# A change to a kernel

A Trainium2 kernel in raw Bass. Each change is traced through the code before it is run; then its result is given, and at the end why.

## The inputs

From the reference program:

~~~python
kernel_name = 'mk_audio_tower_d2_tok_audfeat256_r4_16f496'
~~~

The reference program's inputs, by name, type and shape:

~~~text
x: float32 [64, 375, 16]
L0_tok_W: float32 [64, 256]
L0_tok_b: float32 [64]
L0_tok_gamma: float32 [64]
L0_tok_beta: float32 [64]
L0_attn_Wq: float32 [64, 64]
L0_attn_bq: float32 [64]
L0_attn_Wk: float32 [64, 64]
L0_attn_bk: float32 [64]
L0_attn_Wv: float32 [64, 64]
L0_attn_bv: float32 [64]
L0_attn_Wl: float32 [64, 64]
L0_attn_bl: float32 [64]
L0_attn_gamma: float32 [64]
L0_attn_beta: float32 [64]
L0_ffn_router_w: float32 [32, 64]
L0_ffn_router_b: float32 [32]
L0_ffn_W1: float32 [32, 64, 16]
L0_ffn_b1: float32 [32, 16]
L0_ffn_W2: float32 [32, 16, 64]
L0_ffn_b2: float32 [32, 64]
L1_attn_kw1: float32 [64, 64]
L1_attn_kb1: float32 [64]
L1_attn_kw2: float32 [32, 64]
L1_attn_kb2: float32 [32]
L1_attn_qw1: float32 [64, 64]
L1_attn_qb1: float32 [64]
L1_attn_qw2: float32 [32, 64]
L1_attn_qb2: float32 [32]
L1_attn_vw: float32 [64, 64]
L1_attn_vb: float32 [64]
L1_ffn_sW1: float32 [64, 64]
L1_ffn_sb1: float32 [64]
L1_ffn_sW2: float32 [64, 128]
L1_ffn_sb2: float32 [128]
L1_ffn_sW3: float32 [128, 64]
L1_ffn_sb3: float32 [64]
L1_ffn_eW1: float32 [4, 64, 128]
L1_ffn_eb1: float32 [4, 128]
L1_ffn_eW2: float32 [4, 128, 64]
L1_ffn_eb2: float32 [4, 64]
L1_ffn_eW3: float32 [4, 64, 64]
L1_ffn_eb3: float32 [4, 64]
L1_ffn_gW: float32 [64, 4]
L1_ffn_gb: float32 [4]
~~~

## The kernel

This version passes the check below. Parts that the changes do not touch are left out, as marked.

~~~python
from contextlib import ExitStack
import numpy as np
import concourse.bass as bass
from concourse import mybir
B, SEQ, FEAT = 64, 375, 16
PATCH, STRIDE, D = 16, 8, 64
TOK = (SEQ - PATCH) // STRIDE + 1
BLOCKS = TOK + PATCH // STRIDE - 1
P = 128
HALVES = P // D
HB = B // HALVES
CHUNKS = 4
CB = HB // CHUNKS
CW = CB * TOK
PADW = CW + D - TOK
CJ = CB // 2
TT = 60
NT = CW // (2 * TT)
NE, NH = 32, 16
MT = NE * NH // P
KP = 32
SH1, SH2, EH1, EH2, EX = 64, 128, 128, 64, 4
BANKS = 8
BIG = 2.0 ** 100
EPS = 1e-5
PI = float(np.float32(np.pi))
F32 = mybir.dt.float32
F32R = mybir.dt.float32r
BF16 = mybir.dt.bfloat16
ALU = mybir.AluOpType
ACT = mybir.ActivationFunctionType
LN_EXP = "natural_log_exp_and_others"
AX = mybir.AxisListType
PACK = [
    ("tokW", PATCH * FEAT), ("center", P), ("tokb", 1), ("tokg", 1), ("tokbeta", 1),
    ("mean", P), ("Wq", P), ("Wk", P), ("Wv", P), ("Wl", P), ("bq", 1), ("bk", 1), ("bv", 1), ("bl", 1),
    ("bng", 1), ("bnb", 1), ("avg", P), ("ident", P),
    ("router", HALVES * NE), ("routerb", HALVES * NE), ("one", D), ("rank", HALVES * NE),
    ("W1", MT * P), ("M1", HALVES * MT * P), ("W2", MT * D), ("B2", P),
    ("kw1", P), ("qw1", P), ("kw2", P), ("qw2", P), ("vw", P), ("vb", CB * D), ("causal", TOK),
    ("kb1", 1), ("qb1", 1), ("kb2", 1), ("qb2", 1), ("fold", 1), ("sbias", 1),
    ("gW", HALVES * EX), ("gb", HALVES * EX), ("grank", HALVES * EX),
    ("sW1", P), ("sW2", HALVES * P), ("sW3", D), ("eW1", EX * P), ("eW2", EX * D),
    ("eW3", 2 * D), ("eB3", P), ("gsel", HALVES * 2 * P),
    ("sb1", 1), ("sb2", 1), ("sb3", 1), ("eb1", EX), ("eb2", 2),
]
COL, WIDTH = {}, dict(PACK)
_at = 0
for _n, _w in PACK:
    COL[_n] = _at
    _at += _w
PACKW = _at
CUT1 = COL["mean"]
CUT2 = COL["router"]
HID_ACT, HID_DVE = (0, 1, 3, 5, 6), (2, 4, 7)
GT_AT, GATES_IN = 3, ((), (0, 1), (2,), (3,))
E1_ACT = ((0, 1, 3, 4, 5, 7), (0, 2, 4, 6), (0, 2, 4, 6), (0, 2, 4, 6))
BN_AFTER = 2
OH_AT = 4
AHEAD = 2
def live(c):
    return 0 <= c < CHUNKS
def psum_plan():
    plan, uses, release, count = {}, [0] * BANKS, [0] * BANKS, 0
    def fill(tile, hold=8):
        nonlocal count
        b = release.index(min(release))
        plan[tile] = (b, uses[b])
        uses[b] += 1
        release[b] = count + hold
        count += 1
    fill("setup", 1)
    for s in range(CHUNKS + 9):
        for tile, behind, hold in (("tok", 0, 12), ("var0", 1, 4), ("cen1", 2, 12), ("var1", 3, 4), ("q", 4, 4),
                                   ("k", 4, 5), ("s", 5, 7), ("v", 5, 5), ("pta", 7, 5), ("ptb", 7, 5),
                                   ("pv", 8, 5), ("wl", 9, 5)):
            if live(s - behind):
                fill((tile, s - behind), hold)
    for c in range(CHUNKS):
        if c == BN_AFTER:
            fill("bn1", 4)
        fill(("cen2", c), 12)
    for s in range(CHUNKS + 4):
        for tile, behind, hold in (("var2", 1, 3), ("lg", 4, 3)):
            if live(s - behind):
                fill((tile, s - behind), hold)
    for c in range(CHUNKS + 5):
        if live(c):
            for i in range(HALVES * MT):
                if c == 0 and i == 0:
                    fill(("oh", 0), 3)
                fill(("hid", c, i))
                if i == OH_AT and live(c + 1):
                    fill(("oh", c + 1), 5)
        if live(c - 1):
            fill(("moe", c - 1), 6)
        if live(c - 2):
# ... lines 98 to 109 left out
        for tile, behind, hold in (("st", 0, 4), ("ret", 1, 4), ("cen4", 2, 9), ("var4", 3, 3), ("s1", 4, 4)):
# ... lines 111 to 128 left out
def audio_tower_kernel(nc, xblk, wpack, out):
    plan = psum_plan()
    each = range(CHUNKS)
    with ExitStack() as ctx:
        def sb(name, *free, dt=F32):
            return ctx.enter_context(nc.sbuf_tensor(name, [P, *free], dt))
        def sem(name):
            return ctx.enter_context(nc.semaphore(name))
        bank = [ctx.enter_context(nc.psum_tensor(f"bank{i}", [P, 512], F32)) for i in range(BANKS)]
        filled = [sem(f"filled{i}") for i in range(BANKS)]
        drained = [sem(f"drained{i}") for i in range(BANKS)]
        GT = CHUNKS * NT * HALVES
        W = sb("W", PACKW)
        X = sb("X", CHUNKS, HALVES, CB, BLOCKS)
        tokW = sb("tokW_centred", 2 * D + 1)
# ... lines 144 to 151 left out
        diag = sb("diag", CHUNKS, CB, HALVES, TOK)
# ... lines 153 to 158 left out
        stats = sb("stats", CHUNKS, 6)
        bn = sb("bn", 12)
        h01 = sb("h01", CHUNKS, CW)
# ... lines 162 to 184 left out
        at, hl, x3 = z, q, x2
        xh, xl = (t[:, :, 0:CW].bitcast(F32R) for t in (e, q))
        lg = z[:, :, :].rearrange("p c n -> p (c n)")[:, 0:CHUNKS * NT * HALVES * NE].rearrange(
            "p (c g e) -> p c g e", c=CHUNKS, e=NE)
# ... lines 189 to 192 left out
        h1, h2 = (spent[:, i * CHUNKS * CW:(i + 1) * CHUNKS * CW].rearrange("p (c n) -> p c n", n=CW) for i in range(2))
        h3, x4, s1, s2, ohT, gT, res = h1, x1, z, (h0, h01), routeT, routeT, h2
        ge = pT[:, :, :, :, :].rearrange("p c b h t -> p (c b h t)").rearrange("p (u i n) -> p u i n", u=2, i=4)
        e2 = diag[:, :, :, :, :].rearrange("p c b h t -> p (c b h t)").rearrange("p (u i n) -> p u i n", u=2, i=4)
        def w(name, lo=0, n=None, rows=slice(0, P)):
            n = WIDTH[name] if n is None else n
            return W[rows, COL[name] + lo:COL[name] + lo + n]
        x_loaded = [sem(f"x_loaded{c}") for c in each]
        w_loaded = [sem(f"w_loaded{i}") for i in range(3)]
        out_stored = sem("out_stored")
        CONSTANTS = 9
        constants = sem("constants")
        sq_ready = [sem(f"sq_ready{i}") for i in range(5)]
        ln_ready = [sem(f"ln_ready{i}") for i in range(5)]
        rstd_ready = [sem(f"rstd_ready{i}") for i in range(5)]
        h0_ready, h01_ready, h1_ready = sem("h0_ready"), sem("h01_ready"), sem("h1_ready")
        max_ready, e_ready, sum_ready = sem("max_ready"), sem("e_ready"), sem("sum_ready")
        inv_ready = sem("inv_ready")
        p_ready = [sem(f"p{i}_ready") for i in range(2)]
        stats_ready, bn_step, bn_rstd, y_ready = (sem(n) for n in ("stats_ready", "bn_step", "bn_rstd", "y_ready"))
        route_step, oh_ready = sem("route_step"), sem("oh_ready")
        k_folded, q_folded, kf_ready, qf_ready = (sem(n) for n in ("k_folded", "q_folded", "kf_ready", "qf_ready"))
        weights_split, SPLITS1, SPLITS = sem("weights_split"), 7, 13
        xh_ready, xl_ready = sem("xh_ready"), sem("xl_ready")
        split_moved = [sem(f"split_moved{c}") for c in each]
        gate_step, gate_exp, gp_ready = sem("gate_step"), sem("gate_exp"), sem("gp_ready")
        def ps(tile, rows=slice(0, P), n=CW):
            return bank[plan[tile][0]][rows, 0:n]
        def claim(pe, tile):
            b, use = plan[tile]
            if use:
                pe.wait_ge(drained[b], use)
        def full(tile):
            return filled[plan[tile][0]]
        def arrived(eng, tile):
            b, use = plan[tile]
            eng.wait_ge(filled[b], use + 1)
        def free(tile):
            return drained[plan[tile][0]]
        def evacuated(eng, tile):
            b, use = plan[tile]
            eng.wait_ge(drained[b], use + 1)
        half = [slice(D * h, D * h + D) for h in range(HALVES)]
        block = ctx.enter_context(nc.Block())
        @block.sync
        def _(sp):
            sp.dma_start(W[:, 0:CUT1], wpack[:, 0:CUT1]).then_inc(w_loaded[0], 16)
            sp.dma_start(W[:, CUT1:CUT2], wpack[:, CUT1:CUT2]).then_inc(w_loaded[1], 16)
            for c in range(1, CHUNKS):
                sp.dma_start(X[:, c], xblk[:, c]).then_inc(x_loaded[c], 16)
            sp.dma_start(W[:, CUT2:PACKW], wpack[:, CUT2:PACKW]).then_inc(w_loaded[2], 16)
            for r in range(2):
                for c in each:
                    n = CHUNKS * r + c
# ... lines 247 to 258 left out
        def _(pe):
            mm = nc.tensor.matmul
            def centre(i, src, c):
                t = (f"cen{i}", c)
                claim(pe, t)
                mm(ps(t), w("center"), src[:, c, 0:CW], start=True, stop=True).then_inc(full(t), 1)
            def variance(i, c):
                pe.wait_ge(sq_ready[i], c + 1)
                t = (f"var{i}", c)
                claim(pe, t)
                mm(ps(t), w("mean"), sq[:, c, :], start=True, stop=True).then_inc(full(t), 1)
            def values(t, x, weight):
                claim(pe, t)
                c = t[1]
                for b in range(CB):
                    j, s = b // 2, b % 2
                    last = mm(bank[plan[t][0]][half[s], j * P:j * P + P], x[:, c, b * TOK:b * TOK + D],
                              w(weight), start=True, stop=True)
                last.then_inc(full(t), 1)
            def products(t, stationary, diagonal):
                claim(pe, t)
                c = t[1]
                for b in range(CB):
                    j, s = b // 2, b % 2
                    last = mm(bank[plan[t][0]][half[s], 2 * j * TOK:2 * (j + 1) * TOK],
                              stationary[:, c, b * TOK:b * TOK + D], diagonal[:, c, b, :, :], start=True, stop=True)
                last.then_inc(full(t), 1)
            def weighted_values(t, pairs):
                claim(pe, t)
                c = t[1]
                for j in range(CJ):
                    for h in range(HALVES):
                        last = mm(bank[plan[t][0]][half[h], 2 * j * TOK:2 * (j + 1) * TOK],
                                  v[:, c, j, h, :], pairs[:, c, HALVES * j + h, :, :], start=True, stop=True)
                last.then_inc(full(t), 1)
            pe.wait_ge(w_loaded[0], 16)
            for i in range(2):
                mm(bank[0][:, i * D:i * D + D], w("tokW", i * P, P, half[0]), w("center", 0, D, half[0]),
                   start=True, stop=True)
            mm(bank[0][:, 2 * D:2 * D + 1], w("center"), w("tokb"), start=True, stop=True).then_inc(full("setup"), 1)
            evacuated(pe, "setup")
            for s in range(CHUNKS + 9):
                if live(s):
                    pe.wait_ge(x_loaded[s], 16)
                    claim(pe, ("tok", s))
                    for i in range(2):
                        for h in range(HALVES):
                            last = mm(ps(("tok", s), half[h]), tokW[:, i * D:i * D + D], X[:, s, h, :, i:i + TOK],
                                      start=(i == 0), stop=(i == 1))
                    last.then_inc(full(("tok", s)), 1)
                if live(s - 1):
                    pe.wait_ge(w_loaded[1], 16)
                    variance(0, s - 1)
                if live(s - 2):
                    pe.wait_ge(h0_ready, s - 1)
                    centre(1, h0, s - 2)
                if live(s - 3):
                    variance(1, s - 3)
                if live(s - 4):
# ... lines 318 to 320 left out
                    for n, wn in (("q", "Wq"), ("k", "Wk")):
                        claim(pe, (n, c))
                        mm(ps((n, c)), w(wn), x1[:, c, 0:CW], start=True, stop=True).then_inc(full((n, c)), 1)
                if live(s - 5):
                    c = s - 5
                    pe.wait_ge(constants, CONSTANTS)
                    evacuated(pe, ("q", c))
                    evacuated(pe, ("k", c))
                    products(("s", c), q, diag)
                    values(("v", c), x1, "Wv")
                if live(s - 7):
# ... lines 332 to 334 left out
                    for j, n in enumerate(("pta", "ptb")):
                        claim(pe, (n, c))
                        for i in range(4):
                            g = 4 * j + i
                            last = nc.tensor.transpose(bank[plan[(n, c)][0]][:, i * P:i * P + P],
                                                       twice[:, c, g].rearrange("p i m -> p (i m)"), w("ident"))
                        last.then_inc(full((n, c)), 1)
                if live(s - 8):
                    c = s - 8
                    for n in ("v", "pta", "ptb"):
                        evacuated(pe, (n, c))
                    weighted_values(("pv", c), pT)
                if live(s - 9):
                    c = s - 9
                    evacuated(pe, ("pv", c))
                    claim(pe, ("wl", c))
                    mm(ps(("wl", c)), w("Wl"), at[:, c, :], start=True, stop=True).then_inc(full(("wl", c)), 1)
            for c in each:
                if c == BN_AFTER:
                    pe.wait_ge(bn_step, 1)
                    claim(pe, "bn1")
                    mm(ps("bn1", n=2), w("avg"), bn[:, 0:2], start=True, stop=True).then_inc(full("bn1"), 1)
                pe.wait_ge(h01_ready, c + 1)
                claim(pe, ("cen2", c))
                mm(ps(("cen2", c)), w("center"), h01[:, c, :], start=True, stop=False)
            for s in range(CHUNKS + 4):
                if live(s):
                    pe.wait_ge(y_ready, s + 1)
                    mm(ps(("cen2", s)), w("center"), hl[:, s, 0:CW], start=False, stop=True).then_inc(full(("cen2", s)), 1)
                if live(s - 1):
                    variance(2, s - 1)
                if live(s - 4):
                    t, c = ("lg", s - 4), s - 4
                    pe.wait_ge(w_loaded[2], 16)
                    evacuated(pe, ("cen2", c))
                    claim(pe, t)
                    for r in range(2):
                        mm(ps(t, half[r], NT * HALVES * NE).rearrange("p (u g) -> p u g", u=NT), w("one"),
                           w("routerb").rearrange("p (o g) -> p o g", o=1).broadcast_to([P, NT, HALVES * NE]),
                           start=True, stop=False)
                    for i in range(2 * NT):
                        u, r = i // 2, i % 2
                        last = mm(bank[plan[t][0]][half[r], u * HALVES * NE:(u + 1) * HALVES * NE],
                                  x2[:, c, i * TT:i * TT + D], w("router"), start=False, stop=(i >= 2 * NT - 2))
                    last.then_inc(full(t), 1)
            def one_hot_rows(c):
                t = ("oh", c)
                pe.wait_ge(oh_ready, c + 1)
                claim(pe, t)
                for u in range(NT):
                    for r in range(2):
                        last = mm(bank[plan[t][0]][half[r], 2 * u * TT:2 * (u + 1) * TT], onehot[:, c % 2, u, :],
                                  ident_b[:, :].rearrange("p (s t) -> p s t", s=2)[:, :, 0:TT], start=True, stop=True)
                last.then_inc(full(t), 1)
            def hidden(c, i):
                t = ("hid", c, i)
                claim(pe, t)
                for r in range(2):
                    mm(ps(t), w1s[:, r, i % MT, :], xs[:, i // MT, c, :], start=(r == 0), stop=False)
            def hidden_own(c, i):
                t = ("hid", c, i)
                mm(ps(t), m1s[:, i, :], ohT[:, c, :], start=False, stop=True).then_inc(full(t), 1)
            for c in range(CHUNKS + 5):
                if live(c):
# ... lines 399 to 411 left out
                if live(c - 1):
# ... lines 413 to 415 left out
                    for m in range(MT):
                        for h in range(HALVES):
                            evacuated(pe, ("hid", c - 1, h * MT + m))
                            last = mm(ps(t, half[h]), w("W2", m * D, D), hid[:, (c - 1) % 2, h * MT + m, :],
                               start=False, stop=(m == MT - 1))
                    last.then_inc(full(t), 1)
                if live(c - 2):
                    evacuated(pe, ("moe", c - 2))
# ... lines 424 to 474 left out
            for c in range(CHUNKS + 1):
# ... lines 476 to 494 left out
                if c:
                    evacuated(pe, ("gt", c - 1))
                    for i in range(4):
# ... lines 498 to 500 left out
                        for j in range(2):
                            x = 2 * pair + j
                            evacuated(pe, ("e1", c - 1, h * EX + x))
                            last = mm(ps(t, half[j]), w("eW2", x * D, D), hid[:, (c - 1) % 2, h * EX + x, :],
                                      start=True, stop=True)
                        last.then_inc(full(t), 1)
                        t = ("g", c - 1, i)
                        claim(pe, t)
                        mm(ps(t), gsel[:, i, :], gT[:, c - 1, :], start=True, stop=True).then_inc(full(t), 1)
                    t = ("fin", c - 1)
                    claim(pe, t)
# ... lines 512 to 516 left out
                    for pair in range(2):
                        for h in range(HALVES):
                            evacuated(pe, ("g", c - 1, 2 * h + pair))
                            last = mm(ps(t, half[h]), w("eW3", pair * D, D), ge[:, (c - 1) % 2, 2 * h + pair, :],
                                      start=False, stop=(pair == 1))
                    last.then_inc(full(t), 1)
        @block.scalar
        def _(act):
            f = nc.scalar.activation
            def square(i, tile, c, bias=0.0):
                arrived(act, (tile, c))
                f(sq[:, c, :], ps((tile, c)), ACT.Square, bias=bias).then_inc(sq_ready[i], 1)
            def log_variance(i, c):
                t = (f"var{i}", c)
                arrived(act, t)
                f(lnv[:, c, :], ps(t), ACT.Ln, bias=eps[:, 0:1]).then_inc(free(t), 1)
            def deviation(i, c):
                evacuated(act, (f"var{i}", c))
                f(rstd[:, c, :], lnv[:, c, :], ACT.Exp, scale=-0.5).then_inc(rstd_ready[i], 1)
            def split_hi(x, tile, c):
                evacuated(act, (tile, c))
                f(xh[:, c, :], x[:, c, 0:CW], ACT.Copy).then_inc(xh_ready, 1)
            act.dma_start(X[:, 0], xblk[:, 0]).then_inc(x_loaded[0], 16)
            act.preload_act_table_set(LN_EXP)
            act.wait_ge(constants, 1)
            evacuated(act, "setup")
            for s in range(CHUNKS + 9):
# ... lines 544 to 548 left out
                    deviation(0, s - 1)
                if live(s - 2):
                    square(1, "cen1", s - 2)
                if live(s - 3):
                    log_variance(1, s - 3)
                if live(s - 3):
                    deviation(1, s - 3)
                if live(s - 4):
                    c = s - 4
                    act.wait_ge(w_loaded[1], 16)
                    arrived(act, ("q", c))
                    f(q[:, c, 0:CW], ps(("q", c)), ACT.Identity, bias=w("bq")).then_inc(free(("q", c)), 1)
                if live(s - 5):
                    c = s - 5
                    evacuated(act, ("s", c))
                    f(e[:, c, 0:CW], e[:, c, 0:CW], ACT.Exp, scale=1.0 / D).then_inc(e_ready, 1)
                    arrived(act, ("v", c))
                    f(v[:, c].rearrange("p j h d -> p (j h d)"), ps(("v", c), n=CB * D), ACT.Copy)\
                        .then_inc(free(("v", c)), 1)
                if live(s - 7):
                    c = s - 7
                    arrived(act, ("pta", c))
                    for r in range(2):
                        rows = slice(D * r, D * r + TOK)
                        last = f(pT[rows, c, 0:4, r, :],
                                 bank[plan[("pta", c)][0]][rows, :].rearrange("p (g s n) -> p g s n", s=2, n=D)[:, :, r, 0:TOK],
                                 ACT.Copy)
                    last.then_inc(free(("pta", c)), 1)
                if live(s - 9):
                    c = s - 9
                    arrived(act, ("wl", c))
                    f(hl[:, c, 0:CW], ps(("wl", c)), ACT.Identity, bias=w("bl")).then_inc(free(("wl", c)), 1)
            act.wait_ge(bn_step, 4)
            f(bn[:, 5:6], bank[plan["bn1"][0]][:, 1:2], ACT.Ln, bias=bn[:, 4:5]).then_inc(free("bn1"), 1)
            evacuated(act, "bn1")
            f(bn[:, 6:7], bn[:, 5:6], ACT.Exp, scale=-0.5).then_inc(bn_rstd, 1)
            act.wait_ge(bn_step, 6)
            act.wait_ge(stats_ready, CHUNKS)
            for c in each:
                f(hl[:, c, 0:CW], hl[:, c, 0:CW], ACT.Relu, bias=bn[:, 8:9], scale=bn[:, 7:8]).then_inc(y_ready, 1)
            for s in range(CHUNKS + 4):
                if live(s):
                    square(2, "cen2", s)
                if live(s - 1):
                    log_variance(2, s - 1)
                    deviation(2, s - 1)
                if live(s - 3):
                    split_hi(x2, "cen2", s - 3)
                if live(s - 4):
                    c = s - 4
                    arrived(act, ("lg", c))
                    f(lg[:, c].rearrange("p g e -> p (g e)"), ps(("lg", c), n=NT * HALVES * NE), ACT.Copy)\
                        .then_inc(free(("lg", c)), 1)
            def route_rows(c):
                t = ("oh", c)
                arrived(act, t)
                f(ohT[:, c, :], ps(t), ACT.Copy).then_inc(free(t), 1)
# ... lines 606 to 622 left out
            for c in each:
                for n, dst in (("k1", k1), ("q1", q1)):
                    arrived(act, (n, c))
                    f(dst[:, c, 0:CW], ps((n, c)), ACT.Tanh, bias=w(n[0] + "b1")).then_inc(free((n, c)), 1)
            for c in each:
                for n, dst in (("k2", kf), ("q2", qf)):
                    arrived(act, (n, c))
                    f(dst[:, c, 0:CW], ps((n, c)), ACT.Tanh, bias=w(n[0] + "b2")).then_inc(free((n, c)), 1)
            act.preload_act_table(ACT.Sin)
            for c in each:
                act.wait_ge(k_folded, c + 1)
                f(kf[:, c, 0:CW], kf[:, c, 0:CW], ACT.Sin, bias=w("sbias"), scale=PI).then_inc(kf_ready, 1)
                act.wait_ge(q_folded, c + 1)
                for h in range(HALVES):
# ... lines 637 to 679 left out
        def _(pool):
# ... lines 681 to 700 left out
            def split_lo(x, c, count):
                pool.wait_ge(xh_ready, count)
                pool.tensor_tensor(xl[:, c, :], x[:, c, 0:CW], xh[:, c, :], ALU.subtract).then_inc(xl_ready, 1)
            for name, dst in (("W1", w1s), ("M1", m1s[:, :, :].rearrange("p i m -> p (i m)")), ("B2", b2s[:, :]),
                              ("ident", ident_r), ("gsel", gsel), ("eW1", e1s), ("eB3", b3s)):
# ... lines 706 to 721 left out
                else:
# ... lines 723 to 726 left out
                    pool.wait_ge(weights_split, n)
                    pool.tensor_tensor(lo, src, hi, ALU.subtract).then_inc(weights_split, 1)
                    n += 1
                pool.wait_ge(weights_split, n)
# ... lines 731 to 734 left out
        def _(dve):
            tt, ts, stt = nc.vector.tensor_tensor, nc.vector.tensor_scalar, nc.vector.scalar_tensor_tensor
            def across(column, n):
                return column.rearrange("p (g o) -> p g o", o=1).broadcast_to([column.shape[0], column.shape[1], n])
            def normalise(i, dst, c):
                dve.wait_ge(rstd_ready[i], c + 1)
                t = (f"cen{i}", c)
                tt(dst[:, c, 0:CW], ps(t), rstd[:, c, :], ALU.mult).then_inc(free(t), 1)
            arrived(dve, "setup")
            nc.vector.tensor_copy(tokW[:, :], bank[0][:, 0:2 * D + 1]).then_inc(free("setup"), 1)
            evacuated(dve, "setup")
            for s in range(CHUNKS + 10):
                if live(s - 1):
                    c = s - 1
                    dve.wait_ge(rstd_ready[0], c + 1)
                    t = ("tok", c)
                    stt(out=z[:, c, :], in0=ps(t), scalar=tokW[:, 2 * D:2 * D + 1], in1=rstd[:, c, :],
                        op0=ALU.add, op1=ALU.mult).then_inc(free(t), 1)
                    evacuated(dve, t)
                    ts(h0[:, c, :], z[:, c, :], w("tokg"), w("tokbeta"), ALU.mult, ALU.add).then_inc(h0_ready, 1)
                if live(s - 3):
                    normalise(1, x1, s - 3)
                if live(s - 4):
                    c = s - 4
                    dve.wait_ge(w_loaded[1], 16)
                    dve.wait_ge(constants, CONSTANTS)
                    arrived(dve, ("k", c))
                    for h in range(HALVES):
                        last = ts(diag[half[h], c, :, h, :], ps(("k", c), half[h]).rearrange("p (b t) -> p b t", t=TOK),
                                  w("bk", rows=half[h]), None, ALU.add)
                    last.then_inc(free(("k", c)), 1)
                if live(s - 5):
                    c = s - 5
                    arrived(dve, ("s", c))
                    scores = ps(("s", c)).rearrange("p (b m) -> p b m", b=CB)
                    nc.vector.reduce_max(mx[:, c, :], scores, AX.X).then_inc(max_ready, 1)
                    dve.wait_ge(max_ready, c + 1)
                    tt(e[:, c, 0:CW].rearrange("p (b m) -> p b m", b=CB), scores, across(mx[:, c, :], TOK),
                       ALU.subtract).then_inc(free(("s", c)), 1)
                if live(s - 6):
                    c = s - 6
                    ec = e[:, c, 0:CW].rearrange("p (b m) -> p b m", b=CB)
                    dve.wait_ge(e_ready, c + 1)
                    nc.vector.reduce_sum(rsum[:, c, :], ec, AX.X).then_inc(sum_ready, 1)
                    dve.wait_ge(sum_ready, c + 1)
                    nc.vector.reciprocal(rinv[:, c, :], rsum[:, c, :]).then_inc(inv_ready, 1)
                    dve.wait_ge(inv_ready, c + 1)
                    tt(twice[:, c, :, 0, 0:TOK], ec, across(rinv[:, c, :], TOK), ALU.mult).then_inc(p_ready[0], 1)
                if live(s - 7):
                    c = s - 7
                    arrived(dve, ("ptb", c))
                    for r in range(2):
                        rows = slice(D * r, D * r + TOK)
                        last = nc.vector.tensor_copy(
                            pT[rows, c, 4:8, r, :],
                            bank[plan[("ptb", c)][0]][rows, :].rearrange("p (g s n) -> p g s n", s=2, n=D)[:, :, r, 0:TOK])
                    last.then_inc(free(("ptb", c)), 1)
                if live(s - 8):
                    c = s - 8
                    arrived(dve, ("pv", c))
                    ts(at[:, c, :], ps(("pv", c)), w("bv"), None, ALU.add).then_inc(free(("pv", c)), 1)
                if live(s - 9):
                    c = s - 9
                    evacuated(dve, ("wl", c))
                    nc.vector.bn_stats(stats[:, c, :], hl[:, c, 0:CW]).then_inc(stats_ready, 1)
            dve.wait_ge(stats_ready, CHUNKS)
            nc.vector.bn_aggr(bn[:, 0:2], stats[:, :, :]).then_inc(bn_step, 1)
            arrived(dve, "bn1")
            mean = bank[plan["bn1"][0]][:, 0:1]
            tt(bn[:, 3:4], bn[:, 0:1], mean, ALU.subtract).then_inc(bn_step, 1)
            ts(bn[:, 2:3], mean, -1.0, None, ALU.mult).then_inc(bn_step, 1)
            dve.wait_ge(bn_step, 2)
            stt(out=bn[:, 4:5], in0=bn[:, 3:4], scalar=bn[:, 3:4], in1=eps[:, 0:1], op0=ALU.mult, op1=ALU.add)\
                .then_inc(bn_step, 1)
            dve.wait_ge(bn_rstd, 1)
            tt(bn[:, 7:8], bn[:, 6:7], w("bng"), ALU.mult).then_inc(bn_step, 1)
            dve.wait_ge(bn_step, 5)
            stt(out=bn[:, 8:9], in0=bn[:, 2:3], scalar=bn[:, 7:8], in1=w("bnb"), op0=ALU.mult, op1=ALU.add)\
                .then_inc(bn_step, 1)
            for c in each:
                dve.wait_ge(y_ready, c + 1)
                dve.wait_ge(h01_ready, c + 1)
                tt(h1[:, c, :], h01[:, c, :], hl[:, c, 0:CW], ALU.add).then_inc(h1_ready, 1)
            for c in each:
                normalise(2, x2, c)
            def route(c):
                n = c * 4
                b = c % 2
                evacuated(dve, ("lg", c))
                nc.vector.reduce_max(lmx[:, b, :], lg[:, c], AX.X).then_inc(route_step, 1)
                dve.wait_ge(route_step, n + 1)
                tt(first[:, b], lg[:, c], across(lmx[:, b, :], NE), ALU.is_equal).then_inc(route_step, 1)
                dve.wait_ge(route_step, n + 2)
                by_tile = first[:, b].rearrange("p (u h) e -> p u (h e)", u=NT)
                tt(by_tile, by_tile, w("rank").rearrange("p (o g) -> p o g", o=1).broadcast_to([P, NT, HALVES * NE]),
                   ALU.mult).then_inc(route_step, 1)
                dve.wait_ge(route_step, n + 3)
                nc.vector.reduce_max(lmx[:, b, :], first[:, b], AX.X).then_inc(route_step, 1)
                dve.wait_ge(route_step, n + 4)
                if c >= 2:
# ... lines 835 to 839 left out
            for c in range(CHUNKS + 4):
                if live(c):
                    if c >= 2:
                        arrived(dve, ("moe", c - 2))
                    for i in HID_DVE:
                        t = ("hid", c, i)
                        arrived(dve, t)
                        ts(hid[:, c % 2, i, :], ps(t), 0.0, None, ALU.max).then_inc(free(t), 1)
                    if live(c + 2):
                        route(c + 2)
                if live(c - 1):
                    t = ("moe", c - 1)
                    arrived(dve, t)
                    stt(out=h2[:, c - 1, :], in0=ps(t), scalar=0.0, in1=h1[:, c - 1, :],
                        op0=ALU.max, op1=ALU.add).then_inc(free(t), 1)
                if live(c - 3):
                    normalise(3, x3, c - 3)
            def layer1_values(c):
                t = ("v3", c)
                arrived(dve, t)
                tt(v[:, c].rearrange("p j h d -> p (j h d)"), ps(t, n=CB * D), w("vb"), ALU.add).then_inc(free(t), 1)
            layer1_values(0)
            for c in each:
                for n, folded, dst in (("k2", k_folded, kf), ("q2", q_folded, qf)):
                    evacuated(dve, (n, c))
                    stt(out=dst[:, c, 0:CW], in0=dst[:, c, 0:CW], scalar=w("fold"), in1=dst[:, c, 0:CW],
                        op0=ALU.mult, op1=ALU.min).then_inc(folded, 1)
            for c in range(1, CHUNKS):
                layer1_values(c)
# ... lines 869 to 885 left out
            G = slice(0, P)
# ... lines 887 to 917 left out
            dve.wait_ge(gate_step, 13)
            tt(gc[G], gc[G], rank, ALU.mult).then_inc(gate_step, 1)
            dve.wait_ge(gate_step, 14)
            nc.vector.reduce_max(gs[G, 3, :], gc[G], AX.X).then_inc(gate_step, 1)
            dve.wait_ge(gate_step, 15)
            tt(gm2[G], gc[G], across(gs[G, 3, :], EX), ALU.is_equal).then_inc(gate_step, 1)
            tt(gs[G, 4, :], gs[G, 1, :], gs[G, 0, :], ALU.subtract).then_inc(gate_step, 1)
            dve.wait_ge(gate_exp, 2)
            ts(gs[G, 6, :], gs[G, 5, :], 1.0, None, ALU.add).then_inc(gate_step, 1)
            dve.wait_ge(gate_step, 18)
            nc.vector.reciprocal(gs[G, 2, :], gs[G, 6, :]).then_inc(gate_step, 1)
            dve.wait_ge(gate_step, 19)
            tt(gs[G, 7, :], gs[G, 5, :], gs[G, 2, :], ALU.mult).then_inc(gate_step, 1)
            tt(gm1[G], gm1[G], across(gs[G, 2, :], EX), ALU.mult).then_inc(gate_step, 1)
            dve.wait_ge(gate_step, 20)
            tt(gm2[G], gm2[G], across(gs[G, 7, :], EX), ALU.mult).then_inc(gate_step, 1)
            dve.wait_ge(gate_step, 22)
            tt(gsum[G], gm1[G], gm2[G], ALU.add).then_inc(gate_step, 1)
            dve.wait_ge(gate_step, 23)
            gates = gsum[:, :, :].rearrange("p (t h) e -> p t (h e)", h=HALVES)
            hi, lo = (gp[:, :, :, i * HALVES * EX:(i + 1) * HALVES * EX].rearrange("p c u g -> p (c u) g") for i in range(2))
            nc.vector.tensor_copy(hi, gates).then_inc(gate_step, 1)
            dve.wait_ge(gate_step, 24)
            tt(lo, gates, hi, ALU.subtract).then_inc(gp_ready, 1)
            for c in range(CHUNKS + 1):
                if c < CHUNKS:
                    if c >= 2:
                        arrived(dve, ("e2", c - 2, 3))
                    for i in range(HALVES * EX):
# ... lines 947 to 951 left out
                        if i == 5 and c:
                            t = ("gt", c)
                            arrived(dve, t)
                            nc.vector.tensor_copy(gT[:, c, :], ps(t)).then_inc(free(t), 1)
                if c:
                    for i in range(4):
                        t = ("g", c - 1, i)
                        arrived(dve, t)
                        evacuated(dve, ("e2", c - 1, i))
                        tt(ge[:, (c - 1) % 2, i, :], ps(t), e2[:, (c - 1) % 2, i, :], ALU.mult).then_inc(free(t), 1)
                    t = ("fin", c - 1)
                    arrived(dve, t)
                    stt(out=res[:, c - 1, :], in0=ps(t), scalar=w("sb3"), in1=h3[:, c - 1, :],
                        op0=ALU.add, op1=ALU.add).then_inc(free(t), 1)
def pack_weights(a):
    pack = np.zeros((P, PACKW), np.float32)
    def put(name, block, row=0, lo=0):
        pack[row:row + block.shape[0], COL[name] + lo:COL[name] + lo + block.shape[1]] = block
    def both(name, block):
        for h in range(HALVES):
            put(name, block, D * h, block.shape[1] * h)
    def column(name, vec, lo=0):
        for r in range(0, P, len(vec)):
            put(name, vec[:, None], r, lo)
    eye = np.eye(D, dtype=np.float32)
    ones = np.ones((D, D), np.float32)
    put("tokW", a["L0_tok_W"])
    both("center", eye - np.float32(1.0 / D) * ones)
    both("mean", np.float32(1.0 / D) * ones)
    column("tokb", a["L0_tok_b"])
    column("tokg", a["L0_tok_gamma"])
    column("tokbeta", a["L0_tok_beta"])
    for n in "qkvl":
        both("W" + n, a["L0_attn_W" + n])
        column("b" + n, a["L0_attn_b" + n])
    column("bng", a["L0_attn_gamma"])
    column("bnb", a["L0_attn_beta"])
    pack[:, COL["avg"]:COL["avg"] + P] = np.tile(np.float32(0.5) * eye, (2, 2))
    put("ident", np.eye(P, dtype=np.float32))
    both("router", a["L0_ffn_router_w"].T)
    put("routerb", np.tile(a["L0_ffn_router_b"], (P, HALVES)))
    put("one", np.ones((1, D), np.float32))
    put("rank", np.tile(np.arange(NE, 0, -1, dtype=np.float32), (P, HALVES)))
# ... lines 995 to 1005 left out
    for n in "kq":
        both(n + "w1", a[f"L1_attn_{n}w1"].T)
        both(n + "w2", np.tile(a[f"L1_attn_{n}w2"].T, (1, 2)))
# ... lines 1009 to 1011 left out
    put("vb", np.tile(a["L1_attn_vb"], (P, CB)))
# ... lines 1013 to 1018 left out
    put("gb", np.tile(a["L1_ffn_gb"], (P, HALVES)))
    put("grank", np.tile(np.arange(EX, 0, -1, dtype=np.float32), (P, HALVES)))
# ... lines 1021 to 1040 left out
def kernel(**inputs):
# ... lines 1042 to 1047 left out
    args = [nc.dram_tensor(n, v.shape, F32, kind="ExternalInput").ap() for n, v in arrays.items()]
    out = nc.dram_tensor("out", (P, CHUNKS, CW), F32, kind="ExternalOutput").ap()
# ... lines 1050 to 1054 left out
~~~

## The check

Each version is built for the chip and then run in the instruction-level simulator with its race detector on. The run must end, and the outputs must be finite and agree with the reference within bounds. A version can fail by a data race, a semaphore race, a deadlock, NaN or inf, wrong values, a read of memory that it has not written, or a refusal by the build. The simulator fills memory that was never written with NaN and refuses most reads of bytes that still belong to an earlier tile.

## Change 1, to the kernel above

~~~diff
--- before.py
+++ after.py
@@ -32,7 +32,7 @@
 LN_EXP = "natural_log_exp_and_others"
 AX = mybir.AxisListType
 PACK = [
-    ("tokW", PATCH * FEAT), ("center", P), ("tokb", 1), ("tokg", 1), ("tokbeta", 1),
+    ("tokW", P), ("center", P), ("tokb", 1), ("tokg", 1), ("tokbeta", 1),
     ("mean", P), ("Wq", P), ("Wk", P), ("Wv", P), ("Wl", P), ("bq", 1), ("bk", 1), ("bv", 1), ("bl", 1),
     ("bng", 1), ("bnb", 1), ("avg", P), ("ident", P),
     ("router", HALVES * NE), ("routerb", HALVES * NE), ("one", D), ("rank", HALVES * NE),
@@ -55,18 +55,22 @@
 HID_ACT, HID_DVE = (0, 1, 3, 5, 6), (2, 4, 7)
 GT_AT, GATES_IN = 3, ((), (0, 1), (2,), (3,))
 E1_ACT = ((0, 1, 3, 4, 5, 7), (0, 2, 4, 6), (0, 2, 4, 6), (0, 2, 4, 6))
-BN_AFTER = 2
+RELU_ACT = 2
+BN_AFTER = 1
 OH_AT = 4
 AHEAD = 2
 def live(c):
     return 0 <= c < CHUNKS
 def psum_plan():
-    plan, uses, release, count = {}, [0] * BANKS, [0] * BANKS, 0
+    plan, uses, drains, release, count = {}, [0] * BANKS, [0] * BANKS, [0] * BANKS, 0
+    readers = {"k": 2, "wl": 2}
     def fill(tile, hold=8):
         nonlocal count
         b = release.index(min(release))
-        plan[tile] = (b, uses[b])
+        after = drains[b] + readers.get(tile[0], 1)
+        plan[tile] = (b, uses[b], drains[b], after)
         uses[b] += 1
+        drains[b] = after
         release[b] = count + hold
         count += 1
     fill("setup", 1)
@@ -76,13 +80,13 @@
                                    ("pv", 8, 5), ("wl", 9, 5)):
             if live(s - behind):
                 fill((tile, s - behind), hold)
-    for c in range(CHUNKS):
+    for c in range(RELU_ACT):
         if c == BN_AFTER:
             fill("bn1", 4)
         fill(("cen2", c), 12)
     for s in range(CHUNKS + 4):
-        for tile, behind, hold in (("var2", 1, 3), ("lg", 4, 3)):
-            if live(s - behind):
+        for tile, behind, hold in (("cen2", 0, 10), ("var2", 1, 3), ("lg", 4, 3)):
+            if live(s - behind) and not (tile == "cen2" and s < RELU_ACT):
                 fill((tile, s - behind), hold)
     for c in range(CHUNKS + 5):
         if live(c):
@@ -205,11 +209,11 @@
         sq_ready = [sem(f"sq_ready{i}") for i in range(5)]
         ln_ready = [sem(f"ln_ready{i}") for i in range(5)]
         rstd_ready = [sem(f"rstd_ready{i}") for i in range(5)]
-        h0_ready, h01_ready, h1_ready = sem("h0_ready"), sem("h01_ready"), sem("h1_ready")
+        y_step, h0_ready, h01_ready, h1_ready = sem("y_step"), sem("h0_ready"), sem("h01_ready"), sem("h1_ready")
         max_ready, e_ready, sum_ready = sem("max_ready"), sem("e_ready"), sem("sum_ready")
         inv_ready = sem("inv_ready")
         p_ready = [sem(f"p{i}_ready") for i in range(2)]
-        stats_ready, bn_step, bn_rstd, y_ready = (sem(n) for n in ("stats_ready", "bn_step", "bn_rstd", "y_ready"))
+        bn_step, bn_rstd, y_ready = (sem(n) for n in ("bn_step", "bn_rstd", "y_ready"))
         route_step, oh_ready = sem("route_step"), sem("oh_ready")
         k_folded, q_folded, kf_ready, qf_ready = (sem(n) for n in ("k_folded", "q_folded", "kf_ready", "qf_ready"))
         weights_split, SPLITS1, SPLITS = sem("weights_split"), 7, 13
@@ -219,19 +223,19 @@
         def ps(tile, rows=slice(0, P), n=CW):
             return bank[plan[tile][0]][rows, 0:n]
         def claim(pe, tile):
-            b, use = plan[tile]
+            b, use, before, _ = plan[tile]
             if use:
-                pe.wait_ge(drained[b], use)
+                pe.wait_ge(drained[b], before)
         def full(tile):
             return filled[plan[tile][0]]
         def arrived(eng, tile):
-            b, use = plan[tile]
+            b, use, _, _ = plan[tile]
             eng.wait_ge(filled[b], use + 1)
         def free(tile):
             return drained[plan[tile][0]]
         def evacuated(eng, tile):
-            b, use = plan[tile]
-            eng.wait_ge(drained[b], use + 1)
+            b, _, _, after = plan[tile]
+            eng.wait_ge(drained[b], after)
         half = [slice(D * h, D * h + D) for h in range(HALVES)]
         block = ctx.enter_context(nc.Block())
         @block.sync
@@ -292,9 +296,7 @@
                                   v[:, c, j, h, :], pairs[:, c, HALVES * j + h, :, :], start=True, stop=True)
                 last.then_inc(full(t), 1)
             pe.wait_ge(w_loaded[0], 16)
-            for i in range(2):
-                mm(bank[0][:, i * D:i * D + D], w("tokW", i * P, P, half[0]), w("center", 0, D, half[0]),
-                   start=True, stop=True)
+            mm(bank[0][:, 0:2 * D], w("tokW"), w("center"), start=True, stop=True)
             mm(bank[0][:, 2 * D:2 * D + 1], w("center"), w("tokb"), start=True, stop=True).then_inc(full("setup"), 1)
             evacuated(pe, "setup")
             for s in range(CHUNKS + 9):
@@ -349,7 +351,7 @@
                     evacuated(pe, ("pv", c))
                     claim(pe, ("wl", c))
                     mm(ps(("wl", c)), w("Wl"), at[:, c, :], start=True, stop=True).then_inc(full(("wl", c)), 1)
-            for c in each:
+            for c in range(RELU_ACT):
                 if c == BN_AFTER:
                     pe.wait_ge(bn_step, 1)
                     claim(pe, "bn1")
@@ -359,8 +361,13 @@
                 mm(ps(("cen2", c)), w("center"), h01[:, c, :], start=True, stop=False)
             for s in range(CHUNKS + 4):
                 if live(s):
-                    pe.wait_ge(y_ready, s + 1)
-                    mm(ps(("cen2", s)), w("center"), hl[:, s, 0:CW], start=False, stop=True).then_inc(full(("cen2", s)), 1)
+                    if s < RELU_ACT:
+                        pe.wait_ge(y_ready, s + 1)
+                        mm(ps(("cen2", s)), w("center"), hl[:, s, 0:CW], start=False, stop=True)\
+                            .then_inc(full(("cen2", s)), 1)
+                    else:
+                        pe.wait_ge(h1_ready, s - RELU_ACT + 1)
+                        centre(2, h1, s)
                 if live(s - 1):
                     variance(2, s - 1)
                 if live(s - 4):
@@ -558,6 +565,10 @@
                     act.wait_ge(w_loaded[1], 16)
                     arrived(act, ("q", c))
                     f(q[:, c, 0:CW], ps(("q", c)), ACT.Identity, bias=w("bq")).then_inc(free(("q", c)), 1)
+                    act.wait_ge(constants, CONSTANTS)
+                    arrived(act, ("k", c))
+                    f(diag[half[1], c, :, 1, :], ps(("k", c), half[1]).rearrange("p (b t) -> p b t", t=TOK),
+                      ACT.Identity, bias=w("bk", rows=half[1])).then_inc(free(("k", c)), 1)
                 if live(s - 5):
                     c = s - 5
                     evacuated(act, ("s", c))
@@ -583,8 +594,7 @@
             evacuated(act, "bn1")
             f(bn[:, 6:7], bn[:, 5:6], ACT.Exp, scale=-0.5).then_inc(bn_rstd, 1)
             act.wait_ge(bn_step, 6)
-            act.wait_ge(stats_ready, CHUNKS)
-            for c in each:
+            for c in range(RELU_ACT):
                 f(hl[:, c, 0:CW], hl[:, c, 0:CW], ACT.Relu, bias=bn[:, 8:9], scale=bn[:, 7:8]).then_inc(y_ready, 1)
             for s in range(CHUNKS + 4):
                 if live(s):
@@ -759,10 +769,8 @@
                     dve.wait_ge(w_loaded[1], 16)
                     dve.wait_ge(constants, CONSTANTS)
                     arrived(dve, ("k", c))
-                    for h in range(HALVES):
-                        last = ts(diag[half[h], c, :, h, :], ps(("k", c), half[h]).rearrange("p (b t) -> p b t", t=TOK),
-                                  w("bk", rows=half[h]), None, ALU.add)
-                    last.then_inc(free(("k", c)), 1)
+                    ts(diag[half[0], c, :, 0, :], ps(("k", c), half[0]).rearrange("p (b t) -> p b t", t=TOK),
+                       w("bk", rows=half[0]), None, ALU.add).then_inc(free(("k", c)), 1)
                 if live(s - 5):
                     c = s - 5
                     arrived(dve, ("s", c))
@@ -795,14 +803,15 @@
                     ts(at[:, c, :], ps(("pv", c)), w("bv"), None, ALU.add).then_inc(free(("pv", c)), 1)
                 if live(s - 9):
                     c = s - 9
-                    evacuated(dve, ("wl", c))
-                    nc.vector.bn_stats(stats[:, c, :], hl[:, c, 0:CW]).then_inc(stats_ready, 1)
-            dve.wait_ge(stats_ready, CHUNKS)
+                    arrived(dve, ("wl", c))
+                    nc.vector.bn_stats(stats[:, c, :], ps(("wl", c))).then_inc(free(("wl", c)), 1)
+            for c in each:
+                evacuated(dve, ("wl", c))
             nc.vector.bn_aggr(bn[:, 0:2], stats[:, :, :]).then_inc(bn_step, 1)
             arrived(dve, "bn1")
             mean = bank[plan["bn1"][0]][:, 0:1]
             tt(bn[:, 3:4], bn[:, 0:1], mean, ALU.subtract).then_inc(bn_step, 1)
-            ts(bn[:, 2:3], mean, -1.0, None, ALU.mult).then_inc(bn_step, 1)
+            stt(out=bn[:, 2:3], in0=mean, scalar=-1.0, in1=w("bl"), op0=ALU.mult, op1=ALU.subtract).then_inc(bn_step, 1)
             dve.wait_ge(bn_step, 2)
             stt(out=bn[:, 4:5], in0=bn[:, 3:4], scalar=bn[:, 3:4], in1=eps[:, 0:1], op0=ALU.mult, op1=ALU.add)\
                 .then_inc(bn_step, 1)
@@ -811,7 +820,15 @@
             dve.wait_ge(bn_step, 5)
             stt(out=bn[:, 8:9], in0=bn[:, 2:3], scalar=bn[:, 7:8], in1=w("bnb"), op0=ALU.mult, op1=ALU.add)\
                 .then_inc(bn_step, 1)
-            for c in each:
+            dve.wait_ge(bn_step, 6)
+            for c in range(RELU_ACT, CHUNKS):
+                ts(hl[:, c, 0:CW], hl[:, c, 0:CW], bn[:, 7:8], bn[:, 8:9], ALU.mult, ALU.add).then_inc(y_step, 1)
+            for c in range(RELU_ACT, CHUNKS):
+                dve.wait_ge(y_step, c - RELU_ACT + 1)
+                dve.wait_ge(h01_ready, c + 1)
+                stt(out=h1[:, c, :], in0=hl[:, c, 0:CW], scalar=0.0, in1=h01[:, c, :], op0=ALU.max, op1=ALU.add)\
+                    .then_inc(h1_ready, 1)
+            for c in range(RELU_ACT):
                 dve.wait_ge(y_ready, c + 1)
                 dve.wait_ge(h01_ready, c + 1)
                 tt(h1[:, c, :], h01[:, c, :], hl[:, c, 0:CW], ALU.add).then_inc(h1_ready, 1)
@@ -975,7 +992,8 @@
             put(name, vec[:, None], r, lo)
     eye = np.eye(D, dtype=np.float32)
     ones = np.ones((D, D), np.float32)
-    put("tokW", a["L0_tok_W"])
+    for i in range(2):
+        put("tokW", a["L0_tok_W"][:, i * P:i * P + P], D * i)
     both("center", eye - np.float32(1.0 / D) * ones)
     both("mean", np.float32(1.0 / D) * ones)
     column("tokb", a["L0_tok_b"])
~~~

### Trace

**Step 1, the diff in order.**
- `PACK`: `tokW` goes from 256 columns to 128; later `COL` offsets move down by 128.
- `RELU_ACT = 2`, and `BN_AFTER` goes from 2 to 1.
- `psum_plan`: entries become `(bank, use, before, after)`, with two drains for `k` and `wl`; `cen2` for chunks 2 and 3 moves into the later loop.
- Semaphores: `y_step` is added, `stats_ready` removed.
- `claim`, `arrived` and `evacuated` unpack four fields.
- PE setup: one 128-row matmul replaces two.
- PE `cen2`: chunks 0 and 1 stay accumulated; chunks 2 and 3 use `centre(2, h1, s)`.
- ACT: reads half 1 of the `k` bank into `diag`; Relu for two chunks only.
- DVE: half 0 of `k` only; `bn_stats` reads the `wl` bank; `bl` enters `bn[:, 2:3]`; `y_step` and `h1` for chunks 2 and 3 come first.
- `pack_weights`: `tokW` is stored in two row halves.

**Step 2, setup weights.** `put("tokW", a["L0_tok_W"][:, i * P:i * P + P], D * i)` puts columns 0..127 on rows 0..63 and columns 128..255 on rows 64..127. `center` is block diagonal. Output column `64*i + n` therefore sums only rows of half i, which is exactly the old product i. The output is 128 columns, plus one more in the same bank. The second `start=True` clears bits and not data, and nothing accumulates afterwards. `CUT1` still covers `tokW` and `center`, so `w_loaded[0]` guards both. The values agree.

**Step 3, drain counts.** Is a bank after a two-reader tile counted correctly? Suppose a bank has drains 3 when `("k", 0)` takes it: `before` is 3 and `after` is 5. ACT adds 1 and DVE adds 1. PE waits for 5 in `evacuated(pe, ("k", c))`, and the next tile's `claim` waits for 5 too. Nobody waits for 4, so which engine increments first cannot matter. The filled count still uses `use + 1`, one increment per tile. For `"setup"` and `"bn1"`, `tile[0]` is `"s"` and `"b"`, so the default of 1 holds. The next fill comes only after `before`, so increments of different tiles do not mix. No semaphore race appears here. The plan is partly left out, but no printed tile of the later part is named `k` or `wl`.

**Step 4, the `k` split.** DVE reads partitions 0..63 of the bank and ACT reads 64..127 at the same time. The Trainium skill (PSUM) puts a collision at bank and 32-partition quadrant; these are quadrants 0,1 against 2,3, so the chip allows them. They write disjoint rows of `diag`. ACT waits on `w_loaded[1]` and on `constants, CONSTANTS`, the same guards DVE uses. The bias rows 64..127 match the operand. PE's `products` waits for both drains. This pair holds under the quadrant rule.

**Step 5, PE and plan order for `cen2`.** The plan gives `cen2,0`, `bn1`, `cen2,1`, then at s=1 `var2,0`, at s=2 `cen2,2`, `var2,1`, at s=3 `cen2,3`, `var2,2`, at s=4 `var2,3`, `lg,0`. PE issues c=0, then at c=1 `bn1` and `cen2,1`, then the same sequence. Is there a cycle? `setup` plus 48 tiles put `cen2,0` at count 49 with release 61, `cen2,1` at 51 with release 63, `cen2,2` at 53 with release 63 and `cen2,3` at 55 with release 65. The other tiles up to `lg,3` at 61 rotate over the remaining four banks. DVE computes `h1` for chunks 2 and 3 after `bn_step` 6, which needs `bn1` and ACT's `bn_rstd`, not `cen2,2`. PE's waits on `h1_ready` are 1 and 2, met by chunks 2 and 3 because DVE takes them first. No cycle shows.

**Step 6, batch norm values.** The statistics now omit `bl`. The variance is unchanged by it, and `bn[:, 3:4]` is a difference of two unbiased means. `(mean * -1) - bl` is the negative of the biased mean, while `hl` contains the bias. Step counts: aggregate 1, difference 2, negated mean 3, variance 4, scale 5, shift 6. DVE waits for 6 before reading `bn[:, 7:9]`. The `stt` has one PSUM tensor input. The values agree.

**Step 7, `hl` and `h1`.** ACT writes `hl`; DVE's loop `evacuated(dve, ("wl", c))` needs both drains, so ACT's write has landed before `ts(hl...)`. The scale result is waited for with `y_step` 1 and 2, then `max 0` and the add of `h01` follow `h01_ready` 3 and 4. ACT's Relu touches chunks 0 and 1 only. Removing ACT's `stats_ready` wait is covered by `bn_step` 6, and `bn_stats` no longer reads `hl`. `centre(2, h1, s)` equals the old sum of two products. The definition of `spent` under `h1` is left out; its first writes still follow `bn_step` 6 on DVE. No fault is shown.

**Step 8, the `wl` bank.** PE fills it with `mm(ps(("wl", c)), w("Wl"), at[:, c, :], ...)`. ACT then does `arrived(act, ("wl", c))` and `f(hl[:, c, 0:CW], ps(("wl", c)), ACT.Identity, ...)`. DVE formerly did `evacuated(dve, ("wl", c))` and read `hl` in SBUF. Now it does `arrived(dve, ("wl", c))` and `bn_stats(stats[:, c, :], ps(("wl", c)))`.

Take c=0, s=9: one increment of `filled` releases both engines. Both read all 128 partitions and 360 columns of one bank. Does anything order them? ACT's preceding work at s=9 is `pta` of chunk 2; DVE's is the `reduce_sum`, `reciprocal` and multiply into `twice` of chunk 3, then `ptb` of chunk 2 and `pv` of chunk 1. Neither waits for the other's `wl` read. At c=3, s=12, neither engine has other work in the stage, so both start from the same fill.

The Trainium skill (PSUM) counts ScalarE read with VectorE read on one bank and quadrant as a `PSUM_COLLISION`, with wrong data possible. Unlike step 4, all four quadrants are shared. The other printed double readers are ordered: `tok` and `cen` go through `sq_ready` and `rstd_ready`, and `bn1` goes through `bn_step` 4. Here that ordering was removed.

**Step 9, weighing.** Arithmetic, counts and the PE order hold. The one unordered pair is the ACT and DVE read of the `wl` bank, present in all four chunks. It is read against read, so a detector looking only for a write would let it through; one that follows bank conflicts stops at the first `wl` tile. The forecast is a PSUM bank conflict between ACT's Identity and DVE's `bn_stats`, with the read-only nature of the pair as the main doubt.

Verdict before the run: it fails with a data race (chance of passing: 40 in 100).

### Result

The version failed with a data race.

~~~text
PsumBankConflict: PSUM bank conflict (core 0): Activation READ(bank6) and the earlier DVE READ(bank6) both use PSUM bank 6, partitions 0-31, and nothing orders them: the earlier instruction is DVE instruction #46 and engine Activation is only synchronized with DVE instructions through #39.
Prior Instruction I-1893 : DVE BNStats wait:S[filled6]>=5 out=[dt.float32@stats_set:[[24, 128], [1, 6]]] in=[dt.float32@bank6_set:[[512, 128], [1, 360]]]  update:S[drained6]++1
Current Instruction I-1394 : ACT Activation wait:S[filled6]>=5 out=[dt.float32@q_set:[[1516, 128], [1, 360]]] in=[dt.float32@bank6_set:[[512, 128], [1, 360]], dt.float32@W_set+902:[[6557, 128], [1, 1]], 1, 0] func=ActivationFunctionType.Identity  update:S[drained6]++1
~~~

## Trying a fix

Step 8 found this fault: BNStats (I-1893) and Activation (I-1394) both wait only for `filled6` at 5, then read bank 6. A repair must order them; DVE waiting for ACT's drain restores an order the original already had, while `bn_stats` still reads PSUM.

~~~diff
--- before.py
+++ after.py
@@ -805,4 +805,5 @@
                     c = s - 9
                     arrived(dve, ("wl", c))
+                    dve.wait_ge(free(("wl", c)), plan[("wl", c)][2] + 1)
                     nc.vector.bn_stats(stats[:, c, :], ps(("wl", c))).then_inc(free(("wl", c)), 1)
             for c in each:
~~~

At `before + 1` only ACT can have drained the tile, because DVE's own increment follows its wait. The two reads are then ordered in every chunk, and PE still claims at `before + 2`. ACT's `Identity` never waits for this `bn_stats`, and the original waited at the same place, so a new cycle is unlikely. A later conflict or an alias in the left-out lines remains the main risk. Chance of passing: 86 in 100.

The patched version passed the check.

The pass confirms that the added wait orders the two reads. It cures the fault: `before + 1` needs ACT's drain, and `bn_stats` still reads PSUM. The patched version was not run on a chip. It gives up the overlap of ACT's Identity with `bn_stats` within a chunk. The `arrived` line above the wait is now implied by it.

## Why change 1 failed

The deciding rule comes from the Trainium skill's PSUM page: two engines may not touch one bank and 32-partition quadrant at once, reads included. The page measured a ScalarE read against a VectorE read as an error on 20/20 executes, mostly with wrong data. A run on a chip would meet this collision when the two reads overlap. Before the change, `evacuated(dve, ("wl", c))` and the `hl` copy kept DVE out of the bank.

The trace in hindsight. The forecast was right, and step 8 decided it. Recounted: `cen2,0` sits at count 49 with release 61, `lg,3` at 61, and `bl` at `W` column 902, as the message prints.

The result settles step 9's doubt about a read-only pair: the checker objects to two reads. The patched version keeps the split of `k` by partition half (step 4), the `cen2` order (step 5), the `bl` arithmetic (step 6) and the two drains of `wl` (step 3), so the simulator accepts them. Step 7 left `spent` undefined, and step 3 rested partly on left-out plan lines.

To carry over. When a reader is moved from an SBUF copy to the PSUM bank itself, check whether another engine accesses the same bank and 32-partition quadrant with nothing that orders the two. Two such accesses, reads included, need an order between them, by one semaphore or through a chain of them, while reads of different quadrants do not.
